# DLRM tower in raw Bass: rescheduling of the per-chunk embedding preparation steps (steady loop and prologue) and a single full-width copy of the reduced interactions

A Trainium2 kernel in raw Bass, reviewed for correctness before it was run.

## The reference

~~~python
import numpy as np
import jax
import jax.numpy as jnp
def _softmax(x, axis=-1):
    return jax.nn.softmax(x, axis=axis)
def _gelu(x):
    return jax.nn.gelu(x, approximate=True)
def _silu(x):
    return jax.nn.silu(x)
def _sigmoid(x):
    return jax.nn.sigmoid(x)
def _layernorm(x, axis=-1, eps=1e-05):
    m = jnp.mean(x, axis=axis, keepdims=True)
    v = jnp.var(x, axis=axis, keepdims=True)
    return (x - m) / jnp.sqrt(v + eps)
def _scatter_add(tgt, idx, src, axis=0):
    return tgt.at[idx].add(src)
def _segment_sum(src, seg, n):
    return jax.ops.segment_sum(src, seg, n)
kernel_name = 'mk_dlrm_tower_d1_rec_r8_9e8cac'
def setup_inputs(seed: int=0):
    np.random.seed(seed)
    _w = jnp.asarray
    def _rec_inputs():
        import jax
        import jax.numpy as jnp
        _tk = jax.random.key(seed)
        dense_ctx = jax.random.normal(jax.random.fold_in(_tk, 190), (2048, 16), jnp.float32)
        ids = jnp.stack([jax.random.randint(jax.random.fold_in(_tk, 200 + f), (2048,), 0, v, jnp.int32) for f, v in enumerate([12500, 125000, 12500, 1250, 125000, 1250, 1000, 1250, 1000, 1250, 1000, 1000, 1000, 125000, 125000, 1000, 12500, 12500, 1250, 1000, 12500, 1000, 1000, 1000, 125000, 1000, 12500, 12500, 125000, 12500, 12500, 1000, 1250, 1000, 12500, 12500, 1000, 1000, 12500, 1000])], axis=1)
        tbl_0 = 0.05 * jax.random.normal(jax.random.fold_in(_tk, 500 + 0), (12500, 32), jnp.float32)
        tbl_1 = 0.05 * jax.random.normal(jax.random.fold_in(_tk, 500 + 1), (125000, 32), jnp.float32)
        tbl_2 = 0.05 * jax.random.normal(jax.random.fold_in(_tk, 500 + 2), (12500, 32), jnp.float32)
        tbl_3 = 0.05 * jax.random.normal(jax.random.fold_in(_tk, 500 + 3), (1250, 32), jnp.float32)
        tbl_4 = 0.05 * jax.random.normal(jax.random.fold_in(_tk, 500 + 4), (125000, 32), jnp.float32)
        tbl_5 = 0.05 * jax.random.normal(jax.random.fold_in(_tk, 500 + 5), (1250, 32), jnp.float32)
        tbl_6 = 0.05 * jax.random.normal(jax.random.fold_in(_tk, 500 + 6), (1000, 32), jnp.float32)
        tbl_7 = 0.05 * jax.random.normal(jax.random.fold_in(_tk, 500 + 7), (1250, 32), jnp.float32)
        tbl_8 = 0.05 * jax.random.normal(jax.random.fold_in(_tk, 500 + 8), (1000, 32), jnp.float32)
        tbl_9 = 0.05 * jax.random.normal(jax.random.fold_in(_tk, 500 + 9), (1250, 32), jnp.float32)
        tbl_10 = 0.05 * jax.random.normal(jax.random.fold_in(_tk, 500 + 10), (1000, 32), jnp.float32)
        tbl_11 = 0.05 * jax.random.normal(jax.random.fold_in(_tk, 500 + 11), (1000, 32), jnp.float32)
        tbl_12 = 0.05 * jax.random.normal(jax.random.fold_in(_tk, 500 + 12), (1000, 32), jnp.float32)
        tbl_13 = 0.05 * jax.random.normal(jax.random.fold_in(_tk, 500 + 13), (125000, 32), jnp.float32)
        tbl_14 = 0.05 * jax.random.normal(jax.random.fold_in(_tk, 500 + 14), (125000, 32), jnp.float32)
        tbl_15 = 0.05 * jax.random.normal(jax.random.fold_in(_tk, 500 + 15), (1000, 32), jnp.float32)
        tbl_16 = 0.05 * jax.random.normal(jax.random.fold_in(_tk, 500 + 16), (12500, 32), jnp.float32)
        tbl_17 = 0.05 * jax.random.normal(jax.random.fold_in(_tk, 500 + 17), (12500, 32), jnp.float32)
        tbl_18 = 0.05 * jax.random.normal(jax.random.fold_in(_tk, 500 + 18), (1250, 32), jnp.float32)
        tbl_19 = 0.05 * jax.random.normal(jax.random.fold_in(_tk, 500 + 19), (1000, 32), jnp.float32)
        tbl_20 = 0.05 * jax.random.normal(jax.random.fold_in(_tk, 500 + 20), (12500, 32), jnp.float32)
        tbl_21 = 0.05 * jax.random.normal(jax.random.fold_in(_tk, 500 + 21), (1000, 32), jnp.float32)
        tbl_22 = 0.05 * jax.random.normal(jax.random.fold_in(_tk, 500 + 22), (1000, 32), jnp.float32)
        tbl_23 = 0.05 * jax.random.normal(jax.random.fold_in(_tk, 500 + 23), (1000, 32), jnp.float32)
        tbl_24 = 0.05 * jax.random.normal(jax.random.fold_in(_tk, 500 + 24), (125000, 32), jnp.float32)
        tbl_25 = 0.05 * jax.random.normal(jax.random.fold_in(_tk, 500 + 25), (1000, 32), jnp.float32)
        tbl_26 = 0.05 * jax.random.normal(jax.random.fold_in(_tk, 500 + 26), (12500, 32), jnp.float32)
        tbl_27 = 0.05 * jax.random.normal(jax.random.fold_in(_tk, 500 + 27), (12500, 32), jnp.float32)
        tbl_28 = 0.05 * jax.random.normal(jax.random.fold_in(_tk, 500 + 28), (125000, 32), jnp.float32)
        tbl_29 = 0.05 * jax.random.normal(jax.random.fold_in(_tk, 500 + 29), (12500, 32), jnp.float32)
        tbl_30 = 0.05 * jax.random.normal(jax.random.fold_in(_tk, 500 + 30), (12500, 32), jnp.float32)
        tbl_31 = 0.05 * jax.random.normal(jax.random.fold_in(_tk, 500 + 31), (1000, 32), jnp.float32)
        tbl_32 = 0.05 * jax.random.normal(jax.random.fold_in(_tk, 500 + 32), (1250, 32), jnp.float32)
        tbl_33 = 0.05 * jax.random.normal(jax.random.fold_in(_tk, 500 + 33), (1000, 32), jnp.float32)
        tbl_34 = 0.05 * jax.random.normal(jax.random.fold_in(_tk, 500 + 34), (12500, 32), jnp.float32)
        tbl_35 = 0.05 * jax.random.normal(jax.random.fold_in(_tk, 500 + 35), (12500, 32), jnp.float32)
        tbl_36 = 0.05 * jax.random.normal(jax.random.fold_in(_tk, 500 + 36), (1000, 32), jnp.float32)
        tbl_37 = 0.05 * jax.random.normal(jax.random.fold_in(_tk, 500 + 37), (1000, 32), jnp.float32)
        tbl_38 = 0.05 * jax.random.normal(jax.random.fold_in(_tk, 500 + 38), (12500, 32), jnp.float32)
        tbl_39 = 0.05 * jax.random.normal(jax.random.fold_in(_tk, 500 + 39), (1000, 32), jnp.float32)
        _rk = jax.random.fold_in(_tk, 7)
        W_top1 = 0.176777 * jax.random.normal(jax.random.fold_in(_tk, 801), (32, 512), jnp.float32)
        W_top2 = 0.0441942 * jax.random.normal(jax.random.fold_in(_tk, 802), (512, 256), jnp.float32)
        W_top3 = 0.0625 * jax.random.normal(jax.random.fold_in(_tk, 803), (256, 1), jnp.float32)
        b_top1 = jnp.zeros((512,), jnp.float32)
        b_top2 = jnp.zeros((256,), jnp.float32)
        return (dense_ctx, ids, tbl_0, tbl_1, tbl_2, tbl_3, tbl_4, tbl_5, tbl_6, tbl_7, tbl_8, tbl_9, tbl_10, tbl_11, tbl_12, tbl_13, tbl_14, tbl_15, tbl_16, tbl_17, tbl_18, tbl_19, tbl_20, tbl_21, tbl_22, tbl_23, tbl_24, tbl_25, tbl_26, tbl_27, tbl_28, tbl_29, tbl_30, tbl_31, tbl_32, tbl_33, tbl_34, tbl_35, tbl_36, tbl_37, tbl_38, tbl_39, W_top1, b_top1, W_top2, b_top2, W_top3)
    dense_ctx, ids, tbl_0, tbl_1, tbl_2, tbl_3, tbl_4, tbl_5, tbl_6, tbl_7, tbl_8, tbl_9, tbl_10, tbl_11, tbl_12, tbl_13, tbl_14, tbl_15, tbl_16, tbl_17, tbl_18, tbl_19, tbl_20, tbl_21, tbl_22, tbl_23, tbl_24, tbl_25, tbl_26, tbl_27, tbl_28, tbl_29, tbl_30, tbl_31, tbl_32, tbl_33, tbl_34, tbl_35, tbl_36, tbl_37, tbl_38, tbl_39, W_top1, b_top1, W_top2, b_top2, W_top3 = _rec_inputs()
    def _L0_rec_setup():
        import jax, jax.numpy as jnp
        import numpy as np
        import itertools
        LN_EPS = 0.001
        def _pair_indices(field_num):
            pairs = np.array(list(itertools.combinations(range(field_num), 2)), dtype=np.int32)
            return (pairs[:, 0], pairs[:, 1])
        key = jax.random.key(seed)
        ks = jax.random.split(key, 3)
        B, F, E, P, D = (256, 40, 32, 780, 16)
        x = jax.random.normal(ks[0], (B, F, E), dtype=jnp.float32)
        W = jax.random.normal(ks[1], (P, E, E), dtype=jnp.float32) * (2.0 / (E + E)) ** 0.5
        dense_w = jax.random.normal(ks[2], (P, D), dtype=jnp.float32) * (2.0 / (P + D)) ** 0.5
        dense_b = jnp.zeros((D,), dtype=jnp.float32)
        gamma = jnp.ones((D,), dtype=jnp.float32)
        beta = jnp.zeros((D,), dtype=jnp.float32)
        return {'x': x, 'W': W, 'dense_w': dense_w, 'dense_b': dense_b, 'gamma': gamma, 'beta': beta}
    _L0_rec_all = _L0_rec_setup()
    _L0_rec_in = {k: v for k, v in _L0_rec_all.items() if k in ('W', 'dense_w', 'dense_b', 'gamma', 'beta')}
    del _L0_rec_all
    return {'dense_ctx': dense_ctx, 'ids': ids, 'tbl_0': tbl_0, 'tbl_1': tbl_1, 'tbl_2': tbl_2, 'tbl_3': tbl_3, 'tbl_4': tbl_4, 'tbl_5': tbl_5, 'tbl_6': tbl_6, 'tbl_7': tbl_7, 'tbl_8': tbl_8, 'tbl_9': tbl_9, 'tbl_10': tbl_10, 'tbl_11': tbl_11, 'tbl_12': tbl_12, 'tbl_13': tbl_13, 'tbl_14': tbl_14, 'tbl_15': tbl_15, 'tbl_16': tbl_16, 'tbl_17': tbl_17, 'tbl_18': tbl_18, 'tbl_19': tbl_19, 'tbl_20': tbl_20, 'tbl_21': tbl_21, 'tbl_22': tbl_22, 'tbl_23': tbl_23, 'tbl_24': tbl_24, 'tbl_25': tbl_25, 'tbl_26': tbl_26, 'tbl_27': tbl_27, 'tbl_28': tbl_28, 'tbl_29': tbl_29, 'tbl_30': tbl_30, 'tbl_31': tbl_31, 'tbl_32': tbl_32, 'tbl_33': tbl_33, 'tbl_34': tbl_34, 'tbl_35': tbl_35, 'tbl_36': tbl_36, 'tbl_37': tbl_37, 'tbl_38': tbl_38, 'tbl_39': tbl_39, 'W_top1': W_top1, 'b_top1': b_top1, 'W_top2': W_top2, 'b_top2': b_top2, 'W_top3': W_top3, 'L0_rec_W': _L0_rec_in['W'], 'L0_rec_dense_w': _L0_rec_in['dense_w'], 'L0_rec_dense_b': _L0_rec_in['dense_b'], 'L0_rec_gamma': _L0_rec_in['gamma'], 'L0_rec_beta': _L0_rec_in['beta']}
def reference(dense_ctx, ids, tbl_0, tbl_1, tbl_2, tbl_3, tbl_4, tbl_5, tbl_6, tbl_7, tbl_8, tbl_9, tbl_10, tbl_11, tbl_12, tbl_13, tbl_14, tbl_15, tbl_16, tbl_17, tbl_18, tbl_19, tbl_20, tbl_21, tbl_22, tbl_23, tbl_24, tbl_25, tbl_26, tbl_27, tbl_28, tbl_29, tbl_30, tbl_31, tbl_32, tbl_33, tbl_34, tbl_35, tbl_36, tbl_37, tbl_38, tbl_39, W_top1, b_top1, W_top2, b_top2, W_top3, L0_rec_W, L0_rec_dense_w, L0_rec_dense_b, L0_rec_gamma, L0_rec_beta):
    import jax
    import jax.numpy as jnp
    def _L0_rec_ref(x, W, dense_w, dense_b, gamma, beta):
        import jax, jax.numpy as jnp
        import numpy as np
        import itertools
        LN_EPS = 0.001
        def _pair_indices(field_num):
            pairs = np.array(list(itertools.combinations(range(field_num), 2)), dtype=np.int32)
            return (pairs[:, 0], pairs[:, 1])
        F = x.shape[1]
        idx_i, idx_j = _pair_indices(F)
        xi = x[:, idx_i, :]
        xj = x[:, idx_j, :]
        t = jnp.einsum('bpe,pef->bpf', xi, W)
        p = jnp.einsum('bpf,bpf->bp', t, xj)
        h = p @ dense_w + dense_b
        mu = jnp.mean(h, axis=-1, keepdims=True)
        var = jnp.mean(jnp.square(h - mu), axis=-1, keepdims=True)
        out = (h - mu) * jax.lax.rsqrt(var + LN_EPS) * gamma + beta
        return out
    e = jnp.stack([tbl_0[ids[:, 0]], tbl_1[ids[:, 1]], tbl_2[ids[:, 2]], tbl_3[ids[:, 3]], tbl_4[ids[:, 4]], tbl_5[ids[:, 5]], tbl_6[ids[:, 6]], tbl_7[ids[:, 7]], tbl_8[ids[:, 8]], tbl_9[ids[:, 9]], tbl_10[ids[:, 10]], tbl_11[ids[:, 11]], tbl_12[ids[:, 12]], tbl_13[ids[:, 13]], tbl_14[ids[:, 14]], tbl_15[ids[:, 15]], tbl_16[ids[:, 16]], tbl_17[ids[:, 17]], tbl_18[ids[:, 18]], tbl_19[ids[:, 19]], tbl_20[ids[:, 20]], tbl_21[ids[:, 21]], tbl_22[ids[:, 22]], tbl_23[ids[:, 23]], tbl_24[ids[:, 24]], tbl_25[ids[:, 25]], tbl_26[ids[:, 26]], tbl_27[ids[:, 27]], tbl_28[ids[:, 28]], tbl_29[ids[:, 29]], tbl_30[ids[:, 30]], tbl_31[ids[:, 31]], tbl_32[ids[:, 32]], tbl_33[ids[:, 33]], tbl_34[ids[:, 34]], tbl_35[ids[:, 35]], tbl_36[ids[:, 36]], tbl_37[ids[:, 37]], tbl_38[ids[:, 38]], tbl_39[ids[:, 39]]], axis=1)
    z = _L0_rec_ref(e, L0_rec_W, L0_rec_dense_w, L0_rec_dense_b, L0_rec_gamma, L0_rec_beta)
    z = z.reshape(z.shape[0], -1)
    h = jnp.concatenate([z, dense_ctx], axis=1)
    h = jnp.maximum(h @ W_top1 + b_top1, 0.0)
    h = jnp.maximum(h @ W_top2 + b_top2, 0.0)
    y = h @ W_top3
    return y
_drawn_inputs = setup_inputs
def setup_inputs(seed=0):
    import zlib
    import numpy as np
    out = dict(_drawn_inputs(seed))
    spreads = {'b_top1': (0.0, 0.1),
     'b_top2': (0.0, 0.1),
     'L0_rec_dense_b': (0.0, 0.1),
     'L0_rec_gamma': (1.0, 0.2),
     'L0_rec_beta': (0.0, 0.1)}
    factors = {}
    for name, (base, spread) in spreads.items():
        noise = np.random.default_rng([zlib.crc32(name.encode()), seed]).standard_normal(out[name].shape)
        drawn = base * np.exp(spread * noise) if base else spread * noise
        out[name] = jnp.asarray(drawn.astype(out[name].dtype))
    for name, factor in factors.items():
        out[name] = (out[name] * factor).astype(out[name].dtype)
    return out
~~~

## The kernel before

This version passed the check below.

~~~python
from contextlib import ExitStack
import concourse.bass as bass
from concourse import mybir
F32 = mybir.dt.float32
F32R = mybir.dt.float32r
I32 = mybir.dt.int32
ALU = mybir.AluOpType
ACT = mybir.ActivationFunctionType
P = 128
BATCH = 2048
FIELDS = 40
E = 32
D = 16
LN_EPS = 0.001
CF = P // E
CHUNKS = FIELDS // CF
NB = 256
BT = NB // P
BLOCKS = BATCH // NB
HID1, HID2 = 512, 256
M1, M2 = HID1 // P, HID2 // P
GROUPS = [(J, I) for J in range(CHUNKS) for I in range(J + 1)]
UNITS_OF = [[CF * I + r for r in range(CF if I < J else CF - 1)] for J, I in GROUPS]
GROUPS.append(GROUPS[-1])
UNITS_OF[-1:] = [UNITS_OF[-1][:2], UNITS_OF[-1][2:]]
NG = len(GROUPS)
T_RING, PROD_RING, ROWS_RING = 2, 4, 5
assert NG % T_RING == 0 and NG % PROD_RING == 0 and CHUNKS % ROWS_RING == 0
UNIT0 = [sum(len(u) for u in UNITS_OF[:g]) for g in range(NG)]
NU = sum(len(u) for u in UNITS_OF)
UNIT_LIST = [(i, J) for (J, _), us in zip(GROUPS, UNITS_OF) for i in us]
TILE_GROUPS = [[g for g in range(NG) if any(i % CF == tile for i in UNITS_OF[g])] for tile in range(CF)]
FIRST_G = [J * (J + 1) // 2 for J in range(CHUNKS)] + [NG]
PIECE = 4
RING = 4
PIECES = -(-NU // PIECE)
LEAD = 6
PREP_AT = {}
for _J in range(CHUNKS):
    if _J < 3:
        _split, _pairs = NG - 13 + 3 * _J, NG - 10 + 3 * _J
    else:
        _split, _pairs = FIRST_G[_J - 1] - 2, FIRST_G[_J - 1] + 1
    PREP_AT.setdefault(_split, []).append(("split", _J))
    PREP_AT.setdefault(_pairs, []).append(("pairs", _J))
    PREP_AT.setdefault(_pairs + 1, []).append(("plain", _J))
COLS_SLOT = [J if J < 3 else 3 - (J + 1) % 2 for J in range(CHUNKS)]
COLS_BEFORE = [(1, 0), (1, 1), (1, CHUNKS - 2), (1, CHUNKS - 1), (0, 2)] + [(0, J - 2) for J in range(5, CHUNKS)]
MLP_PE = {10: "z", 16: "ct", 19: "h1a", 22: "h1b", 25: "h2-0", 27: "h2-1", 29: "h2-2", 31: "h2-3", 34: "y"}
MLP_ACT = {12: "std", 20: "h1a", 23: "h1b", 32: "h2", 35: "y"}
MLP_DVE = {12: "stats", 14: "norm", 18: "cat"}
def prep_steps(k, g, first, last):
    for what, J in PREP_AT.get(g, ()):
        ahead = J < 3
        if not (ahead and last):
            yield what, (k + 1 if ahead else k), J
def dlrm_tower(nc, ids, tables, ctx_in, w_stack, dw_rows, sel, scale_shift, w1, b1, w2, b2, w3, ident_in, y_out):
    with ExitStack() as stack:
        def sb(name, shape, dt=F32):
            return stack.enter_context(nc.sbuf_tensor(name, shape, dt))
        def psum(name, shape):
            return stack.enter_context(nc.psum_tensor(name, shape, F32))
        def sem(name):
            return stack.enter_context(nc.semaphore(name))
        t_ps = [psum(f"t_ps{n}", [P, CF, NB]) for n in range(T_RING)]
        h_ps = psum("h_ps", [P, 512])
        pair_ps = psum("pair_ps", [P, CF // 2, NB])
        plain_ps = psum("plain_ps", [P, 512])
        mlp_ps = psum("mlp_ps", [P, 512])
        w_raw = sb("w_raw", [P, RING, PIECE * P])
        w_split = sb("w_split", [P, NU * P], F32R)
        dw = sb("dw", [P, NU * D])
        idx = sb("idx", [P, CHUNKS, BT * CF], I32)
        x_rows = sb("x_rows", [P, ROWS_RING, BT, P])
        x_hl = sb("x_hl", [P, 2, BT * CF, 2, E], F32R)
        x_stack = sb("x_stack", [P, FIELDS, NB], F32R)
        x_cols = sb("x_cols", [P, 4, NB])
        prod = sb("prod", [P, PROD_RING, CF, NB])
        ident = sb("ident", [P, P])
        ident_r = sb("ident_r", [P, P], F32R)
        h_sb = sb("h_sb", [P, NB])
        sel_sb = sb("sel_sb", [P, D])
        stats = sb("stats", [P, BT, 6])
        mv = sb("mv", [P, BT, 2])
        var = sb("var", [P, BT])
        std = sb("std", [P, BT])
        rstd = sb("rstd", [P, BT])
        cat = sb("cat", [P, BT, 2 * D])
        ss = sb("ss", [2 * D, 2])
        cat_t = sb("cat_t", [2 * D, NB])
        w1_sb = sb("w1_sb", [2 * D, HID1])
        b1_sb = sb("b1_sb", [P, M1])
        w2_sb = sb("w2_sb", [P, M1, HID2])
        b2_sb = sb("b2_sb", [P, M2])
        w3_sb = sb("w3_sb", [P, M2])
        assert RING * PIECE * P >= (M1 + M2) * NB
        mlp_sb = w_raw[:, :, :].rearrange("p r c -> p (r c)")
        a1 = mlp_sb[:, 0:M1 * NB].rearrange("p (m b) -> p m b", b=NB)
        a2 = mlp_sb[:, M1 * NB:(M1 + M2) * NB].rearrange("p (m b) -> p m b", b=NB)
        y_sb = sb("y_sb", [1, NB])
        s_const = sem("s_const")
        s_dw = sem("s_dw")
        s_raw = [sem(f"s_raw{n}") for n in range(RING)]
        s_whi = sem("s_whi")
        s_w = sem("s_w")
        s_idx = [sem(f"s_idx{J}") for J in range(CHUNKS)]
        s_slot = sem("s_slot")
        s_x = [sem(f"s_x{n}") for n in range(ROWS_RING)]
        s_hi = sem("s_hi")
        s_hl = sem("s_hl")
        s_pair = sem("s_pair")
        s_stack = sem("s_stack")
        s_plain = sem("s_plain")
        s_cols = sem("s_cols")
        s_ident = sem("s_ident")
        s_t = sem("s_t")
        s_prod = sem("s_prod")
        s_red = sem("s_red")
        s_ones = sem("s_ones")
        s_h = sem("s_h")
        s_z = sem("s_z")
        s_st = sem("s_st")
        s_carry = sem("s_carry")
        s_var = sem("s_var")
        s_std = sem("s_std")
        s_ctx = sem("s_ctx")
        s_norm = sem("s_norm")
        s_catps = sem("s_catps")
        s_cat = sem("s_cat")
        s_h1 = sem("s_h1")
        s_a1 = sem("s_a1")
        s_h2 = sem("s_h2")
        s_a2 = sem("s_a2")
        s_yps = sem("s_yps")
        s_y = sem("s_y")
        s_out = sem("s_out")
        N_CONST = 8
        GATHERED = 16 * BT * CF
        TURNS = CHUNKS // ROWS_RING
        def gathered(k, J):
            return k * (TURNS * GATHERED) + (J // ROWS_RING + 1) * GATHERED
        block = stack.enter_context(nc.Block())
        @block.sync
        def _(sp):
            def load_ids(k, J):
                sp.dma_start(idx[:, J, :], ids[k, J]).then_inc(s_idx[J], 16)
            def load_ctx(k):
                sp.dma_start(cat[:, :, D:2 * D], ctx_in[k].rearrange("(t p) d -> p t d", p=P)).then_inc(s_ctx, 16)
            def store_y(k):
                sp.wait_ge(s_y, k + 1)
                sp.dma_start(y_out[k], y_sb[:, :]).then_inc(s_out, 16)
            for J in range(CHUNKS):
                load_ids(0, J)
            for dst, src in ((ident, ident_in), (sel_sb, sel), (ss, scale_shift), (w1_sb, w1), (b1_sb, b1),
                             (w2_sb, w2), (b2_sb, b2), (w3_sb, w3)):
                sp.dma_start(dst[:], src).then_inc(s_const, 16)
            load_ctx(0)
            def load_weights(n):
                cols = min(PIECE, NU - n * PIECE) * P
                if n >= RING:
                    sp.wait_ge(s_w, n - RING + 1)
                src = w_stack[:, n * PIECE * P:n * PIECE * P + cols].rearrange("(r e) c -> r e c", r=1)
                sp.dma_start(w_raw[:, n % RING, 0:cols], src.to_broadcast([4, E, cols])).then_inc(s_raw[n % RING], 16)
            n = 0
            for J in range(CHUNKS):
                while n < PIECES and n * PIECE < UNIT0[FIRST_G[min(J + 4, CHUNKS - 1)]] + CF:
                    load_weights(n)
                    n += 1
                if J == 0:
                    for c in range(CF):
                        sp.dma_start(dw[E * c:E * c + E, :],
                                     dw_rows[c:c + 1, :].to_broadcast([E, NU * D])).then_inc(s_dw, 16)
                sp.wait_ge(s_x[J % ROWS_RING], gathered(0, J))
                load_ids(1, J)
            while n < PIECES:
                load_weights(n)
                n += 1
            def body(k, first=False, last=False):
                for J in range(CHUNKS):
                    if not (first or last):
                        sp.wait_ge(s_x[J % ROWS_RING], gathered(k, J))
                        load_ids(k + 1, J)
                if not first:
                    store_y(k - 1)
                    sp.wait_ge(s_catps, k)
                    load_ctx(k)
            body(0, first=True)
            with sp.Fori(1, BLOCKS - 1) as k:
                body(k)
            body(BLOCKS - 1, last=True)
            store_y(BLOCKS - 1)
            sp.wait_ge(s_out, 16 * BLOCKS)
        @block.gpsimd
        def _(pool):
            def body(k, first=False):
                for J in range(CHUNKS):
                    pool.wait_ge(s_idx[J], (k + 1) * 16)
                    if not first or J >= ROWS_RING:
                        pool.wait_ge(s_plain, k * CHUNKS + (J + 1 - ROWS_RING))
                    pool.sem_inc(s_slot, 1)
                    for t in range(BT):
                        for c in range(CF):
                            pool.indirect_dma_start(
                                x_rows[:, J % ROWS_RING, t, E * c:E * c + E], None, tables[CF * J + c],
                                bass.IndirectOffsetOnAxis(ap=idx[:, J, t * CF + c:t * CF + c + 1], axis=0),
                            ).then_inc(s_x[J % ROWS_RING], 16)
            body(0, first=True)
            with pool.Fori(1, BLOCKS) as k:
                body(k)
        @block.scalar
        def _(act):
            def round_weights(n):
                cols = min(PIECE, NU - n * PIECE) * P
                act.wait_ge(s_raw[n % RING], 16 * (n // RING + 1))
                nc.scalar.activation(w_split[:, n * PIECE * P:n * PIECE * P + cols], w_raw[:, n % RING, 0:cols],
                                     ACT.Copy).then_inc(s_whi, 1)
            def prep(what, k, J):
                if what == "split":
                    act.wait_ge(s_x[J % ROWS_RING], gathered(k, J))
                    if J >= 2 or not (isinstance(k, int) and k == 0):
                        act.wait_ge(s_pair, k * CHUNKS + (J - 1))
                    nc.scalar.activation(x_hl[:, J % 2, :, 0, :],
                                         x_rows[:, J % ROWS_RING].rearrange("p t (c e) -> p (t c) e", e=E),
                                         ACT.Copy).then_inc(s_hi, 1)
                elif what == "pairs":
                    act.wait_ge(s_pair, k * CHUNKS + (J + 1))
                    for c in range(2):
                        for half in range(2):
                            last = nc.scalar.activation(
                                x_stack[P // 2 * half:P // 2 * (half + 1), CF * J + c:CF * J + CF:2, :],
                                pair_ps[P // 2 * c:P // 2 * (c + 1), :, :], ACT.Copy)
                    last.then_inc(s_stack, 1)
                else:
                    act.wait_ge(s_plain, k * CHUNKS + (J + 1))
                    back, chunk = COLS_BEFORE[J]
                    if not (isinstance(k, int) and k < back):
                        act.wait_ge(s_prod, k * NG + (FIRST_G[chunk + 1] - back * NG))
                    nc.scalar.activation(x_cols[:, COLS_SLOT[J], :], plain_ps[:, 0:NB], ACT.Copy).then_inc(s_cols, 1)
            def mlp(k, step):
                if step == "std":
                    act.wait_ge(s_var, k + 1)
                    nc.scalar.activation(std[:, :], var[:, :], ACT.Sqrt).then_inc(s_std, 1)
                elif step in ("h1a", "h1b"):
                    half = int(step == "h1b")
                    act.wait_ge(s_h1, k * 2 + (half + 1))
                    for m in range(2):
                        last = nc.scalar.activation(a1[:, 2 * half + m, :], mlp_ps[:, m * NB:m * NB + NB], ACT.Relu,
                                                    bias=b1_sb[:, 2 * half + m:2 * half + m + 1])
                    last.then_inc(s_a1, 1)
                elif step == "h2":
                    act.wait_ge(s_h2, k + 1)
                    for m in range(M2):
                        last = nc.scalar.activation(a2[:, m, :], mlp_ps[:, m * NB:m * NB + NB], ACT.Relu,
                                                    bias=b2_sb[:, m:m + 1])
                    last.then_inc(s_a2, 1)
                elif step == "y":
                    act.wait_ge(s_yps, k + 1)
                    if not (isinstance(k, int) and k == 0):
                        act.wait_ge(s_out, k * 16)
                    nc.scalar.activation(y_sb[:, :], mlp_ps[0:1, 0:NB], ACT.Copy).then_inc(s_y, 1)
            def save_h(k):
                act.wait_ge(s_red, (k + 1) * NG)
                if not (isinstance(k, int) and k == 0):
                    act.wait_ge(s_z, k)
                for r in range(CF):
                    last = nc.scalar.activation(h_sb[E * r:E * r + D, :], h_ps[E * r:E * r + D, 0:NB], ACT.Copy)
                last.then_inc(s_h, 1)
            def body(k, first=False, last=False):
                for g in range(NG):
                    if first:
                        for n in pieces_at(g):
                            round_weights(n)
                    for step in prep_steps(k, g, first, last):
                        prep(*step)
                    if not first and g in MLP_ACT:
                        mlp(k - 1, MLP_ACT[g])
                save_h(k)
            act.wait_ge(s_const, 16 * N_CONST)
            nc.scalar.activation(ident_r[:, :], ident[:, :], ACT.Copy).then_inc(s_ident, 1)
            for n in pieces_at(-1):
                round_weights(n)
            for step in PROLOGUE:
                prep(*step)
            act.wait_ge(s_ones, 1)
            body(0, first=True)
            with act.Fori(1, BLOCKS - 1) as k:
                body(k)
            body(BLOCKS - 1, last=True)
            for step in ("std", "h1a", "h1b", "h2", "y"):
                mlp(BLOCKS - 1, step)
        @block.vector
        def _(dve):
            nc.vector.memset(h_sb[:, :], 1.0).then_inc(s_ones, 1)
            def split_weights(n):
                cols = min(PIECE, NU - n * PIECE) * P
                w = w_split[P // 2:P, n * PIECE * P:n * PIECE * P + cols]
                dve.wait_ge(s_whi, n + 1)
                nc.vector.tensor_tensor(w, w_raw[P // 2:P, n % RING, 0:cols], w.bitcast(F32),
                                        ALU.subtract).then_inc(s_w, 1)
            def prep(what, k, J):
                if what == "split":
                    dve.wait_ge(s_hi, k * CHUNKS + (J + 1))
                    nc.vector.tensor_tensor(x_hl[:, J % 2, :, 1, :],
                                            x_rows[:, J % ROWS_RING].rearrange("p t (c e) -> p (t c) e", e=E),
                                            x_hl[:, J % 2, :, 0, :].bitcast(F32), ALU.subtract).then_inc(s_hl, 1)
            def multiply(k, g):
                J, I = GROUPS[g]
                n = len(UNITS_OF[g])
                if I == 0:
                    dve.wait_ge(s_cols, k * CHUNKS + (J + 1))
                dve.wait_ge(s_t, k * NG + (g + 1))
                if g >= PROD_RING or not (isinstance(k, int) and k == 0):
                    dve.wait_ge(s_red, k * NG + (g + 1 - PROD_RING))
                xj = x_cols[:, COLS_SLOT[J], :].rearrange("p (u b) -> p u b", u=1).to_broadcast([P, n, NB])
                nc.vector.tensor_tensor(prod[:, g % PROD_RING, 0:n, :], t_ps[g % T_RING][:, 0:n, :], xj,
                                        ALU.mult).then_inc(s_prod, 1)
            def mlp(k, step):
                z = mlp_ps[:, 0:BT * D].rearrange("p (t d) -> p t d", d=D)
                if step == "stats":
                    dve.wait_ge(s_z, k + 1)
                    for t in range(BT):
                        last = nc.vector.bn_stats(stats[:, t, :], z[:, t, :])
                    last.then_inc(s_st, 1)
                    dve.wait_ge(s_st, k * 3 + 1)
                    dve.sem_inc(s_carry, 1)
                    for t in range(BT):
                        last = nc.vector.bn_aggr(mv[:, t, :], stats[:, t, :])
                    last.then_inc(s_st, 1)
                    dve.wait_ge(s_st, k * 3 + 2)
                    nc.vector.tensor_scalar(var[:, :], mv[:, :, 1], LN_EPS, None, ALU.add).then_inc(s_var, 1)
                elif step == "norm":
                    dve.wait_ge(s_std, k + 1)
                    nc.vector.reciprocal(rstd[:, :], std[:, :]).then_inc(s_st, 1)
                    dve.wait_ge(s_st, k * 3 + 3)
                    if not (isinstance(k, int) and k == 0):
                        dve.wait_ge(s_catps, k)
                    for t in range(BT):
                        last = nc.vector.tensor_scalar(cat[:, t, 0:D], z[:, t, :], mv[:, t, 0:1], rstd[:, t:t + 1],
                                                       ALU.subtract, ALU.mult)
                    last.then_inc(s_norm, 1)
                elif step == "cat":
                    dve.wait_ge(s_catps, k + 1)
                    nc.vector.tensor_scalar(cat_t[:, :], mlp_ps[0:2 * D, 0:NB], ss[:, 0:1], ss[:, 1:2],
                                            ALU.mult, ALU.add).then_inc(s_cat, 1)
            def body(k, first=False, last=False):
                for g in range(NG):
                    if first:
                        for n in pieces_at(g):
                            split_weights(n)
                    multiply(k, g)
                    for step in prep_steps(k, g, first, last):
                        prep(*step)
                    if not first and g in MLP_DVE:
                        mlp(k - 1, MLP_DVE[g])
            dve.wait_ge(s_const, 16 * N_CONST)
            for n in pieces_at(-1):
                split_weights(n)
            for step in PROLOGUE:
                prep(*step)
            body(0, first=True)
            with dve.Fori(1, BLOCKS - 1) as k:
                body(k)
            body(BLOCKS - 1, last=True)
            for step in ("stats", "norm", "cat"):
                mlp(BLOCKS - 1, step)
        @block.tensor
        def _(pe):
            def prep(what, k, J):
                again = not (isinstance(k, int) and k == 0)
                if what == "pairs":
                    pe.wait_ge(s_hl, k * CHUNKS + (J + 1))
                    if J or again:
                        pe.wait_ge(s_stack, k * CHUNKS + J)
                    for q in range(CF // 2):
                        for t in range(BT):
                            two = x_hl[:, J % 2, t * CF + 2 * q:t * CF + 2 * q + 2, :, :].rearrange("p c h e -> p (c h e)")
                            last = nc.tensor.matmul(pair_ps[:, q, t * P:t * P + P], two, ident_r[:, :],
                                                    start=True, stop=True)
                    last.then_inc(s_pair, 1)
                elif what == "plain":
                    if J or again:
                        pe.wait_ge(s_cols, k * CHUNKS + J)
                    for t in range(BT):
                        last = nc.tensor.transpose(plain_ps[:, t * P:t * P + P], x_rows[:, J % ROWS_RING, t, :], ident[:, :])
                    last.then_inc(s_plain, 1)
            def interact(k, g):
                J, I = GROUPS[g]
                if I == J:
                    pe.wait_ge(s_stack, k * CHUNKS + (J + 1))
                if isinstance(k, int) and k == 0:
                    pe.wait_ge(s_w, (UNIT0[g] + len(UNITS_OF[g]) - 1) // PIECE + 1)
                if g >= T_RING or not (isinstance(k, int) and k == 0):
                    pe.wait_ge(s_prod, k * NG + (g + 1 - T_RING))
                for r, i in enumerate(UNITS_OF[g]):
                    u = UNIT0[g] + r
                    last = nc.tensor.matmul(t_ps[g % T_RING][:, r, :], w_split[:, u * P:u * P + P], x_stack[:, i, :],
                                            start=True, stop=True)
                last.then_inc(s_t, 1)
            def reduce(k, g):
                pe.wait_ge(s_prod, k * NG + (g + 1))
                if g == 0:
                    if isinstance(k, int) and k == 0:
                        pe.wait_ge(s_dw, 16 * CF)
                    else:
                        pe.wait_ge(s_h, k)
                for r, i in enumerate(UNITS_OF[g]):
                    u, tile = UNIT0[g] + r, i % CF
                    last = nc.tensor.matmul(h_ps[E * tile:E * tile + D, 0:NB], dw[:, u * D:u * D + D],
                                            prod[:, g % PROD_RING, r, :], start=(g == TILE_GROUPS[tile][0]),
                                            stop=(g == TILE_GROUPS[tile][-1]), tile_position=(0, E * tile))
                last.then_inc(s_red, 1)
            def mlp(k, step):
                if step == "z":
                    pe.wait_ge(s_h, k + 1)
                    if not (isinstance(k, int) and k == 0):
                        pe.wait_ge(s_y, k)
                    for t in range(BT):
                        last = nc.tensor.matmul(mlp_ps[:, t * D:t * D + D], h_sb[:, t * P:t * P + P], sel_sb[:, :],
                                                start=True, stop=True)
                    last.then_inc(s_z, 1)
                elif step == "ct":
                    pe.wait_ge(s_norm, k + 1)
                    pe.wait_ge(s_ctx, k * 16 + 16)
                    for t in range(BT):
                        last = nc.tensor.transpose(mlp_ps[0:2 * D, t * P:t * P + P], cat[:, t, :], ident[:, :])
                    last.then_inc(s_catps, 1)
                elif step in ("h1a", "h1b"):
                    half = int(step == "h1b")
                    if half:
                        pe.wait_ge(s_a1, k * 2 + 1)
                    else:
                        pe.wait_ge(s_cat, k + 1)
                    for m in range(2):
                        c = (2 * half + m) * P
                        last = nc.tensor.matmul(mlp_ps[:, m * NB:m * NB + NB], w1_sb[:, c:c + P], cat_t[:, :],
                                                start=True, stop=True)
                    last.then_inc(s_h1, 1)
                elif step.startswith("h2"):
                    m, part = divmod(int(step[-1]), 2)
                    if step == "h2-0":
                        pe.wait_ge(s_a1, k * 2 + 2)
                    for q in range(part * M1 // 2, (part + 1) * M1 // 2):
                        last = nc.tensor.matmul(mlp_ps[:, m * NB:m * NB + NB], w2_sb[:, q, m * P:m * P + P],
                                                a1[:, q, :], start=(q == 0), stop=(q == M1 - 1))
                    if step == "h2-3":
                        last.then_inc(s_h2, 1)
                elif step == "y":
                    pe.wait_ge(s_a2, k + 1)
                    for q in range(M2):
                        last = nc.tensor.matmul(mlp_ps[0:1, 0:NB], w3_sb[:, q:q + 1], a2[:, q, :],
                                                start=(q == 0), stop=(q == M2 - 1))
                    last.then_inc(s_yps, 1)
            def body(k, first=False, last=False):
                for g in range(NG):
                    if g + T_RING < NG:
                        interact(k, g + T_RING)
                    elif not last:
                        interact(k + 1, g + T_RING - NG)
                    reduce(k, g)
                    for step in prep_steps(k, g, first, last):
                        prep(*step)
                    if not first and g in MLP_PE:
                        mlp(k - 1, MLP_PE[g])
            pe.wait_ge(s_const, 16 * N_CONST)
            pe.wait_ge(s_ident, 1)
            for step in PROLOGUE:
                prep(*step)
            for g in range(T_RING):
                interact(0, g)
            body(0, first=True)
            with pe.Fori(1, BLOCKS - 1) as k:
                body(k)
            body(BLOCKS - 1, last=True)
            for step in MLP_PE.values():
                mlp(BLOCKS - 1, step)
def pieces_at(g):
    def needed(to):
        return PIECES if to >= NG else -(-(UNIT0[to]) // PIECE)
    return range(needed(g + LEAD) if g >= 0 else 0, needed(g + 1 + LEAD))
PROLOGUE = [("split", 0, 0), ("split", 0, 1), ("pairs", 0, 0), ("plain", 0, 0), ("split", 0, 2),
            ("pairs", 0, 1), ("plain", 0, 1), ("pairs", 0, 2), ("plain", 0, 2)]
_TABLES = [f"tbl_{f}" for f in range(FIELDS)]
def kernel(**inputs):
    import numpy as np
    import concourse.bacc as bacc
    from concourse.bass_utils import run_bass_kernel_spmd
    nc = bacc.Bacc("TRN2", target_bir_lowering=False, num_devices=1)
    x = {n: np.ascontiguousarray(a) for n, a in inputs.items()}
    ids = x["ids"].reshape(BLOCKS, BT, P, CHUNKS, CF).transpose(0, 3, 2, 1, 4).reshape(BLOCKS, CHUNKS, P, BT * CF)
    pair = {}
    for i in range(FIELDS):
        for j in range(i + 1, FIELDS):
            pair[i, j] = len(pair)
    none = len(pair)
    rows = np.array([[pair.get((i, CF * J + c), none) for c in range(CF)] for i, J in UNIT_LIST])
    w_pad = np.concatenate([x["L0_rec_W"], np.zeros((1, E, E), np.float32)])
    w_stack = w_pad[rows].transpose(2, 0, 1, 3).reshape(E, NU * P)
    dw_pad = np.concatenate([x["L0_rec_dense_w"], np.zeros((1, D), np.float32)])
    dw_rows = dw_pad[rows].transpose(1, 0, 2).reshape(CF, NU * D)
    sel = np.zeros((P, D), np.float32)
    for r in range(CF):
        sel[E * r:E * r + D] = np.eye(D, dtype=np.float32)
    sel[D] = x["L0_rec_dense_b"]
    scale_shift = np.stack([np.concatenate([x["L0_rec_gamma"], np.ones(D, np.float32)]),
                            np.concatenate([x["L0_rec_beta"], np.zeros(D, np.float32)])], axis=1)
    arrays = {
        "ids_in": ids,
        **{n: x[n] for n in _TABLES},
        "ctx_in": x["dense_ctx"].reshape(BLOCKS, NB, D),
        "w_stack": w_stack, "dw_rows": dw_rows, "sel": sel, "scale_shift": scale_shift,
        "w1": x["W_top1"], "b1": x["b_top1"].reshape(M1, P).T,
        "w2": x["W_top2"].reshape(M1, P, HID2).transpose(1, 0, 2), "b2": x["b_top2"].reshape(M2, P).T,
        "w3": x["W_top3"].reshape(M2, P).T, "ident": np.eye(P, dtype=np.float32),
    }
    arrays = {n: np.ascontiguousarray(a) for n, a in arrays.items()}
    dram = {n: nc.dram_tensor(f"{n}_dram", a.shape, mybir.dt.from_np(a.dtype), kind="ExternalInput").ap()
            for n, a in arrays.items()}
    y = nc.dram_tensor("y", (BLOCKS, 1, NB), F32, kind="ExternalOutput").ap()
    dlrm_tower(nc, dram["ids_in"], [dram[n] for n in _TABLES], dram["ctx_in"], dram["w_stack"], dram["dw_rows"],
               dram["sel"], dram["scale_shift"], dram["w1"], dram["b1"], dram["w2"], dram["b2"], dram["w3"],
               dram["ident"], y)
    r = run_bass_kernel_spmd(nc, [{f"{n}_dram": a for n, a in arrays.items()}], core_ids=[0])
    return r.results[0]["y"].reshape(BATCH, 1)
~~~

## The change

The "split" step of each embedding chunk becomes two steps, "round" on ScalarE and "sub" on VectorE, each with its own place in the group schedule, so that neither engine waits long for the other. The plain transpose of a chunk now comes one group after its subtraction and one group before the pair transposes, which makes `x_cols` ready earlier for chunks 3 to 9. The four 16-partition copies of `h_ps` into `h_sb` become one 128-partition copy. For that, the rows of ones that carry the dense bias are set once in PSUM instead of in SBUF.

~~~diff
--- before.py
+++ after.py
@@ -37,14 +37,18 @@
 LEAD = 6
 PREP_AT = {}
 for _J in range(CHUNKS):
     if _J < 3:
-        _split, _pairs = NG - 13 + 3 * _J, NG - 10 + 3 * _J
+        _steps = {"round": FIRST_G[CHUNKS - 1] + 3 * _J - 1, "sub": FIRST_G[CHUNKS - 1] + 3 * _J + 1,
+                  "plain": FIRST_G[CHUNKS - 1] + 3 * _J + 2, "pairs": FIRST_G[CHUNKS - 1] + 3 * _J + 3}
+    elif _J < 5:
+        _steps = {"round": FIRST_G[_J - 1] - 3, "sub": FIRST_G[_J - 1] - 1,
+                  "plain": FIRST_G[_J - 1], "pairs": FIRST_G[_J - 1] + 1}
     else:
-        _split, _pairs = FIRST_G[_J - 1] - 2, FIRST_G[_J - 1] + 1
-    PREP_AT.setdefault(_split, []).append(("split", _J))
-    PREP_AT.setdefault(_pairs, []).append(("pairs", _J))
-    PREP_AT.setdefault(_pairs + 1, []).append(("plain", _J))
+        _steps = {"round": FIRST_G[_J - 1] - 2, "sub": FIRST_G[_J - 1],
+                  "plain": FIRST_G[_J - 1] + 1, "pairs": FIRST_G[_J - 1] + 2}
+    for _what, _g in _steps.items():
+        PREP_AT.setdefault(_g, []).append((_what, _J))
 COLS_SLOT = [J if J < 3 else 3 - (J + 1) % 2 for J in range(CHUNKS)]
 COLS_BEFORE = [(1, 0), (1, 1), (1, CHUNKS - 2), (1, CHUNKS - 1), (0, 2)] + [(0, J - 2) for J in range(5, CHUNKS)]
 MLP_PE = {10: "z", 16: "ct", 19: "h1a", 22: "h1b", 25: "h2-0", 27: "h2-1", 29: "h2-2", 31: "h2-3", 34: "y"}
 MLP_ACT = {12: "std", 20: "h1a", 23: "h1b", 32: "h2", 35: "y"}
@@ -214,9 +218,9 @@
                 act.wait_ge(s_raw[n % RING], 16 * (n // RING + 1))
                 nc.scalar.activation(w_split[:, n * PIECE * P:n * PIECE * P + cols], w_raw[:, n % RING, 0:cols],
                                      ACT.Copy).then_inc(s_whi, 1)
             def prep(what, k, J):
-                if what == "split":
+                if what == "round":
                     act.wait_ge(s_x[J % ROWS_RING], gathered(k, J))
                     if J >= 2 or not (isinstance(k, int) and k == 0):
                         act.wait_ge(s_pair, k * CHUNKS + (J - 1))
                     nc.scalar.activation(x_hl[:, J % 2, :, 0, :],
@@ -229,9 +233,9 @@
                             last = nc.scalar.activation(
                                 x_stack[P // 2 * half:P // 2 * (half + 1), CF * J + c:CF * J + CF:2, :],
                                 pair_ps[P // 2 * c:P // 2 * (c + 1), :, :], ACT.Copy)
                     last.then_inc(s_stack, 1)
-                else:
+                elif what == "plain":
                     act.wait_ge(s_plain, k * CHUNKS + (J + 1))
                     back, chunk = COLS_BEFORE[J]
                     if not (isinstance(k, int) and k < back):
                         act.wait_ge(s_prod, k * NG + (FIRST_G[chunk + 1] - back * NG))
@@ -261,11 +265,9 @@
             def save_h(k):
                 act.wait_ge(s_red, (k + 1) * NG)
                 if not (isinstance(k, int) and k == 0):
                     act.wait_ge(s_z, k)
-                for r in range(CF):
-                    last = nc.scalar.activation(h_sb[E * r:E * r + D, :], h_ps[E * r:E * r + D, 0:NB], ACT.Copy)
-                last.then_inc(s_h, 1)
+                nc.scalar.activation(h_sb[:, :], h_ps[:, 0:NB], ACT.Copy).then_inc(s_h, 1)
             def body(k, first=False, last=False):
                 for g in range(NG):
                     if first:
                         for n in pieces_at(g):
@@ -280,26 +282,25 @@
             for n in pieces_at(-1):
                 round_weights(n)
             for step in PROLOGUE:
                 prep(*step)
-            act.wait_ge(s_ones, 1)
             body(0, first=True)
             with act.Fori(1, BLOCKS - 1) as k:
                 body(k)
             body(BLOCKS - 1, last=True)
             for step in ("std", "h1a", "h1b", "h2", "y"):
                 mlp(BLOCKS - 1, step)
         @block.vector
         def _(dve):
-            nc.vector.memset(h_sb[:, :], 1.0).then_inc(s_ones, 1)
+            nc.vector.memset(h_ps[:, 0:NB], 1.0).then_inc(s_ones, 1)
             def split_weights(n):
                 cols = min(PIECE, NU - n * PIECE) * P
                 w = w_split[P // 2:P, n * PIECE * P:n * PIECE * P + cols]
                 dve.wait_ge(s_whi, n + 1)
                 nc.vector.tensor_tensor(w, w_raw[P // 2:P, n % RING, 0:cols], w.bitcast(F32),
                                         ALU.subtract).then_inc(s_w, 1)
             def prep(what, k, J):
-                if what == "split":
+                if what == "sub":
                     dve.wait_ge(s_hi, k * CHUNKS + (J + 1))
                     nc.vector.tensor_tensor(x_hl[:, J % 2, :, 1, :],
                                             x_rows[:, J % ROWS_RING].rearrange("p t (c e) -> p (t c) e", e=E),
                                             x_hl[:, J % 2, :, 0, :].bitcast(F32), ALU.subtract).then_inc(s_hl, 1)
@@ -400,8 +401,9 @@
                 pe.wait_ge(s_prod, k * NG + (g + 1))
                 if g == 0:
                     if isinstance(k, int) and k == 0:
                         pe.wait_ge(s_dw, 16 * CF)
+                        pe.wait_ge(s_ones, 1)
                     else:
                         pe.wait_ge(s_h, k)
                 for r, i in enumerate(UNITS_OF[g]):
                     u, tile = UNIT0[g] + r, i % CF
@@ -476,10 +478,9 @@
 def pieces_at(g):
     def needed(to):
         return PIECES if to >= NG else -(-(UNIT0[to]) // PIECE)
     return range(needed(g + LEAD) if g >= 0 else 0, needed(g + 1 + LEAD))
-PROLOGUE = [("split", 0, 0), ("split", 0, 1), ("pairs", 0, 0), ("plain", 0, 0), ("split", 0, 2),
-            ("pairs", 0, 1), ("plain", 0, 1), ("pairs", 0, 2), ("plain", 0, 2)]
+PROLOGUE = [(what, 0, J) for J in range(3) for what in ("round", "sub", "plain", "pairs")]
 _TABLES = [f"tbl_{f}" for f in range(FIELDS)]
 def kernel(**inputs):
     import numpy as np
     import concourse.bacc as bacc
~~~

## The check

The check is the build for the chip, then a run in the instruction-level simulator with its race detector on. The run must end, and the outputs must be finite and agree with the reference within bounds. The ways it can end:

A. it passes
B. a data race: two accesses to the same memory (SBUF, PSUM or DRAM) that nothing orders, a PSUM bank conflict among them
C. a semaphore race: a wait that different increments can meet, or an increment or clear that is not ordered with a wait and can change what the wait sees
D. deadlock or hang: instructions wait on each other for ever, whether the build finds the cycle, the simulator stops, or the run times out
E. NaN or inf turns up in an output or on the way
F. wrong values: finite, but they differ from the reference by more than the check allows
G. a read of memory that was never written or still holds another tile's data, or an access out of bounds
H. the build refuses the kernel: no space, an operand or instruction that the hardware rules do not allow, or a check of the builder such as low-precision accumulation
I. the chip stops the program with an error

## The review, before the run

**x_rows, gathers against the PE transposes (least trusted).** The writers are the indirect DMAs, which increment `s_x[J % ROWS_RING]`. The readers are ACT "round", DVE "sub" and PE "plain". Only ACT waits on the gather: `act.wait_ge(s_x[J % ROWS_RING], gathered(k, J))`. PE "plain" has one wait, `pe.wait_ge(s_cols, k * CHUNKS + J)`, and that is skipped when `J or again` is false.

In the old order "pairs" preceded "plain" on PE. Its `pe.wait_ge(s_hl, ...)` carried the chain `s_x` → `s_hi` → `s_hl` to the transpose. Now "plain" comes first.

*In the steady body* the chain survives by another path. "plain" always sits at the "sub" group plus one: 2/3, 5/6, 10/11, 15/16, 21/22, 28/29, 36/37, and 46/47, 49/50, 52/53 for the chunks prepared ahead. `reduce(k, g)` runs before the steps of g and waits `s_prod >= k*NG + g+1`. DVE runs multiply(g) after the "sub" of g-1, so that count implies the subtraction and hence the gather.

*In the prologue* there is no `reduce`. `PROLOGUE` is now round, sub, plain, pairs for each J. PE skips the first two, so after `s_const` and `s_ident` its first work is plain(0,0), with no wait at all. It transposes `x_rows[:, 0, t, :]` while the 8 gathers of chunk 0 may be unissued or in flight. The DMA page of the Trainium skill says that only the full completion count shows that data has landed, and here that is 128 on `s_x[0]`.

plain(0,1) has seen only `s_hl >= 1` and `s_cols >= 1`, which speak for chunk 0. plain(0,2) likewise lacks chunk 2. All three are unordered reads against DMA writes. Bytes not yet written would be NaN.

**x_rows reuse.** Pool refills slot 0 for chunk 5 after `s_plain >= 1`. That count no longer implies that round(0) and sub(0) have read the slot, nor that the wait for 128 on `s_x[0]` has passed. This is a second unordered pair, and a possible semaphore race, from the same cause. It probably appears later, because 40 gathers are issued before chunk 5.

**x_hl.** Round J waits for pairs J-2 through `s_pair`. The new groups keep pairs J-2 earlier (chunk 5 rounds at 8, pairs 3 at 4). Safe.

**x_stack.** Chunk 0 of the next block is rewritten after pairs at 48. Its last use, group 45, is issued by PE at body group 43. interact(k+1,0) at 54 waits on `s_stack`. Safe.

**x_cols.** `COLS_BEFORE` still matches the previous owner of each slot. Chunk 4 at group 6 waits for products 0 to 5, which are already multiplied. Safe.

**plain_ps and pair_ps.** `s_cols` and `s_stack` still guard their reuse. Safe.

**h_ps and h_sb.** The DVE memset is followed by `s_ones`, on which PE now waits before the first reduce. ACT reads after `s_red`, so it is ordered through PE. By the PSUM page, a start clears bits and not data, and unwritten partitions of a quadrant keep their data. Rows 16 to 31 of each quadrant therefore stay 1.0 for all 8 blocks. `sel` has the bias at row 16 and zeros in the other such rows. Later blocks wait `s_h` before reducing and ACT waits `s_z` before overwriting `h_sb`. Safe.

**Deadlock.** The prologue orders are ACT round/plain/pairs, DVE sub, PE plain/pairs, and each wait has an earlier producer. In the body, chunk 3 reaches `x_cols` at group 3 and is needed at group 6. `prep_steps` skips the ahead steps of the last block on every engine. No cycle found.

**Space and build rules.** PSUM stays at 8 banks. The memset writes fp32, and the 128×256 ACT copy is legal.

The race detector should meet the unordered `x_rows` pair first. The NaN fill could be reported before it if the transpose runs ahead of every gather.

Chances: A 3%, B 71%, C 5%, D 2%, E 9%, F 2%, G 6%, H 1%, I 1%.

Forecast: B

## The result

The version produced NaN or inf.

~~~text
NonfiniteError: plain_ps has 4096 nan elements, 12.5%
~~~

## The repair

A later version passed the same check. Against the failing version:

~~~diff
--- before.py
+++ after.py
@@ -369,7 +369,6 @@
             def prep(what, k, J):
                 again = not (isinstance(k, int) and k == 0)
                 if what == "pairs":
-                    pe.wait_ge(s_hl, k * CHUNKS + (J + 1))
                     if J or again:
                         pe.wait_ge(s_stack, k * CHUNKS + J)
                     for q in range(CF // 2):
@@ -379,6 +378,7 @@
                                                     start=True, stop=True)
                     last.then_inc(s_pair, 1)
                 elif what == "plain":
+                    pe.wait_ge(s_hl, k * CHUNKS + (J + 1))
                     if J or again:
                         pe.wait_ge(s_cols, k * CHUNKS + J)
                     for t in range(BT):
~~~

## Which parts matter

Each of these was run through the same check:

- only the part of the repair at lines 372 to 372 (from `pe.wait_ge(s_hl, k * CHUNKS + (J + 1))`) of the failing version: read memory that it had not written, or went out of bounds ("RuntimeError: Attempt to read data for sbuf tensor x_hl (id: 11) accessed memory that's uninitialized")
- only the part of the repair at lines 382 to 382 (from `if J or again:`) of the failing version: passed the check

## Why

**The fault.** In the new prologue, PE transposes `x_rows` without waiting for the gathers that fill it. `PROLOGUE` is now `[(what, 0, J) for J in range(3) for what in ("round", "sub", "plain", "pairs")]`. On PE, "round" and "sub" do nothing, so "plain" of chunk 0 is its first step after `pe.wait_ge(s_const, 16 * N_CONST)` and `pe.wait_ge(s_ident, 1)`. Those two waits cover the constants and `ident_r`, and say nothing of `s_x`. The only wait inside "plain" is on `s_cols`, and it is skipped when J is 0 and k is 0.

Before the change, "pairs" came first for each chunk. Its `pe.wait_ge(s_hl, k * CHUNKS + (J + 1))` also protected the later transpose. The chain is gather → `s_x` → ACT "round" → `s_hi` → DVE "sub" → `s_hl` → PE. Swapping the two steps left the wait behind in "pairs", one step too late.

**The message.** 4096 elements at 12.5% means a region of 32768, which is 128 × 256. That is the size of `plain_ps[:, 0:NB]`, the view that ACT copies into `x_cols`.

One indirect DMA fills `x_rows[:, J % ROWS_RING, t, E * c:E * c + E]`, that is 128 partitions by 32 columns. After the transpose these become 32 partitions by 128 columns, or 4096 elements. A chunk has BT·CF = 8 such gathers, and one of eight is 12.5%. That fits a transpose at which seven blocks were filled, while one still held the NaN of memory never written.

**The repair.** The added `pe.wait_ge(s_hl, k * CHUNKS + (J + 1))` in "plain" removes the fault; run alone, it passes. It is a true cure. `s_hl` rises once per chunk, after DVE "sub", which waits on ACT "round", which waits for the full gather count. It also restores what `s_plain` promises to Pool: once chunk J has been transposed, ACT and DVE have read its slot too.

Deleting the same wait from "pairs" cures nothing. Run alone, it opens a second hole: "pairs" multiplies from `x_hl` before all that it reads has been written, and the simulator stops with "accessed memory that's uninitialized". With the wait in "plain" the deletion is harmless, because PE issues "plain" of each chunk before its "pairs" and the count is the same. It only drops a redundant wait.

The single copy of `h_ps` and the memset of ones in PSUM have no part in the failure: the repair leaves them alone, and the repaired version passes. The repair also keeps the retimed groups of the steady body. Its wait runs there too, but by the code `reduce` already implies it.

**Not settled.** The message does not name the chunk or the gather. Chunks 1 and 2 of the prologue have the same hole, since `s_cols` there speaks only for the chunk before. Which instruction raised the error is not printed. Nor is it shown why the unordered access to `x_rows` did not appear first as a race or as an uninitialised read.

## On a chip

Probably yes, though no chip run is shown: the code lets PE read SBUF rows whose gather may be in flight, and the Trainium skill's DMA page says that only the full completion count means the data has landed. On a chip the late rows would hold whatever bytes were there before, so `x_cols` for the first block could be wrong without any error, depending on timing.

## The review in hindsight

The review named the cause and the place: after `s_const` and `s_ident`, PE's first work is "plain(0,0), with no wait at all", while the 8 gathers "may be unissued or in flight". The deciding step was asking which wait had carried the gather chain to the transpose in the old order, and then replaying the new prologue on PE alone. Its argument that the steady body stays ordered through `reduce` holds in the code, though no run tests it alone: the repaired "plain" waits on `s_hl` in the steady body as well.

It chose another letter, B, with E at 9%. The step behind that was "The race detector should meet the unordered `x_rows` pair first", for which it gave no reason.

It also made the NaN conditional: "if the transpose runs ahead of every gather." That is too strong. A chunk arrives in eight separate DMAs, each filling its own 32 columns, so one late gather is enough, and the message shows exactly one eighth. The loop over `t` and `c` in Pool's body showed this before any run. In the prologue these slots are being filled for the first time, so in the simulator a late block is NaN rather than stale data. Which report would come first could not be read from the code.

## What to carry to other kernels

When two steps of one engine are swapped, list the waits the first one carried and ask which of them the second relied on without stating it. Put the wait on the first consumer in the new order; a later wait on the same in-order engine for the same semaphore and count is then redundant, provided that nothing lowers the semaphore and the first consumer is issued before it on every path. Check the prologue separately, because it may lack the waits that order the same steps in the steady loop. An early read of a buffer being filled for the first time may be reported as NaN or as an uninitialised read, and not as a race.
